# A change to a kernel

A Trainium2 kernel in raw Bass. Each change is traced through the code before it is run; then its result is given, and at the end why.

## The inputs

From the reference program:

~~~python
kernel_name = 'mk_decoder_preln_d1_seqx_r4_e66c12'
~~~

The reference program's inputs, by name, type and shape:

~~~text
x: float32 [16, 100, 512]
ctx_2048: float32 [16, 361, 512]
L0_attn_w_qkv: float32 [3072, 512]
L0_attn_w_o: float32 [512, 2048]
L0_attn_qn_g: float32 [128]
L0_attn_qn_b: float32 [128]
L0_attn_kn_g: float32 [128]
L0_attn_kn_b: float32 [128]
L0_xattn_Wq: float32 [512, 512]
L0_xattn_Wk: float32 [512, 512]
L0_xattn_Wv: float32 [512, 512]
L0_ffn_W_up: float32 [2048, 512]
L0_ffn_W_gate: float32 [2048, 512]
L0_ffn_W_down: float32 [512, 2048]
~~~

## The kernel

This version passes the check below. Parts that the changes do not touch are left out, as marked.

~~~python
from contextlib import ExitStack
import numpy as np
import concourse.bass as bass
from concourse import mybir
F32 = mybir.dt.float32
F16 = mybir.dt.float16
BF16 = mybir.dt.bfloat16
I32 = mybir.dt.int32
ALU = mybir.AluOpType
ACT = mybir.ActivationFunctionType
AX = mybir.AxisListType
NB, S, DM = 16, 100, 512
KT = DM // 128
H, HKV, D = 16, 4, 128
# ... lines 15 to 19 left out
XH, XD = 32, 16
# ... lines 21 to 24 left out
HALF = D // 2
SX = 64.0
SW = 256.0
SA = 32.0
SH = 8.0
VW = 2 * XD
NT = DM // 128
HT = XH // NT
RT = 4
NU = NT * NC // 2
# ... lines 35 to 41 stand in the diff
    cos = np.concatenate([np.cos(f), np.cos(f)], -1).astype(np.float32)
    sin = np.concatenate([-np.sin(f), np.sin(f)], -1).astype(np.float32)
    c = np.zeros((128, C_END), np.float32)
    c[:, C_ID:C_ID + 128] = np.eye(128)
    c[:S, C_COS:C_COS + D] = cos
    c[:S, C_SIN:C_SIN + D] = sin
    c[:, C_COST:C_COST + S] = cos.T
    c[:, C_SINT:C_SINT + S] = sin.T
# ... lines 50 to 55 stand in the diff
        self.eng, self.sem, self.n, self.turn, self.per = eng, sem, 0, 0, 0
    def did(self, ins):
        ins.then_inc(self.sem, 1)
        self.n += 1
    def wait(self, back=0):
        self.eng.wait_ge(self.sem, self.turn + (self.n - back))
    def chain(self, ins):
        self.did(ins)
        self.wait()
# ... lines 65 to 70 left out
def build(nc, x, wqkv, wo, wx, ctxt, wffn, gains, bcols, consts, out):
    with ExitStack() as ctx:
        def sb(name, shape, dt=F32):
            return ctx.enter_context(nc.sbuf_tensor(name, shape, dt))
        def sem(name):
            return ctx.enter_context(nc.semaphore(name))
        xres = sb("xres", [S, NB, DM])
        cst = sb("cst", [128, C_END])
        gain = sb("gain", [S, 4 * D])
        bcol = sb("bcol", [128, 4])
        stageb = sb("stageb", [128, 2 * KT * 512])
        stage = stageb[:, :].rearrange("p (t k n) -> p t k n", t=2, k=KT)
# ... lines 83 to 89 stand in the diff
        region2 = sb("region2", [128, 5 * 512])
        region3 = sb("region3", [128, H * S])
        def carver(region=arena):
            at = [0]
            def carve(shape, dt=F32):
                n = int(np.prod(shape[1:]))
                words = n * (2 if dt in (F16, BF16) else 4) // 4
# ... lines 97 to 107 left out
        wqh = carve([128, 6, KT, 512], F16)
        wql = carve([128, 6, KT, 512], F16)
        wohl = carve([128, 4, 2, 4, DM], F16)
# ... lines 111 to 113 left out
        ch = carve([128, KT, CTXP], F16)
        cl = carve([128, KT, CTXP], F16)
# ... lines 116 to 131 left out
        ah = carve([128, H, S], F16)
        al = carve([128, H, S], F16)
# ... lines 134 to 137 left out
        osum = carve([S, DM])
# ... lines 139 to 148 left out
        fh = carve([128, KT, UB * S], F16)
        fl = carve([128, KT, UB * S], F16)
        sg = [carve([128, UB * S]) for _ in range(2)]
        hd = [carve([128, UB * S]) for _ in range(2)]
        hh = [carve([128, UB * S], F16) for _ in range(2)]
        hl = [carve([128, UB * S], F16) for _ in range(2)]
        carve([128, 96])
        wf = carve([128, 12, 4, 512], BF16)
        fstages = [stage[:, 0], stage[:, 1]] + [carve([128, 4, 512]) for _ in range(2)]
# ... lines 158 to 164 stand in the diff
        stats3 = sb("stats3", [S, UB, 6])
        statc3 = sb("statc3", [S, UB, 6])
        mv3 = sb("mv3", [S, UB, 2])
        ms3 = sb("ms3", [S, UB])
        rs3 = sb("rs3", [S, UB])
        ms1 = sb("ms1", [S, 1])
        nwt = sb("nwt", [128, 3, 32])
        rs1 = sb("rs1", [S, 1])
        xn = sb("xn", [S, DM])
        xh = sb("xh", [128, KT, S], F16)
        xl = sb("xl", [128, KT, S], F16)
# ... lines 176 to 181 left out
        vv = sb("vv", [S, HKV * D])
        xn3 = [tb[:, 0], tb[:, 1], ub[:, 0], ub[:, 1]]
        wgt = [qk[:, :].rearrange("p g h s -> p (g h s)")[:, 0:1024].bitcast(BF16),
               region2[:, 0:1024].bitcast(BF16)]
        smax = sb("smax", [S, H])
        negm = sb("negm", [S, H])
        rsum = sb("rsum", [S, H])
        rinv = sb("rinv", [S, H])
        A = [ctx.enter_context(nc.psum_tensor(f"A{i}", [128, 512], F32)) for i in range(2)]
        B = [ctx.enter_context(nc.psum_tensor(f"B{i}", [128, 512], F32)) for i in range(2)]
# ... lines 192 to 204 stand in the diff
                   d_xn=1, d_zT=5, d_xlo=1, d_negm=4, d_t=5, d_u=5, d_ssq=5, d_rstd=1, d_rinv=4,
                   d_alo=4, d_x1=1, g_w=5, g_z=5, g_p=4,
                   pe_xT2=1, pe_proj=7, pe_T=4, pe_sc=6, pe_pv=4, pe_oT=2,
                   a_ctx=1, a_x2=1, a_sq2=4, a_v2=3, a_T=4, a_e=6, a_o=4, a_abs=3,
                   d_xn2=1, d_ctx=1, d_x2=1, d_ssq2=4, d_rstd2=1, d_T=4, d_on=2, d_x2out=2,
                   g_kn=4,
                   pe_xT3=4, pe_up=16, pe_dn=16, a_x3=4, a_sg=16, a_hh=16,
                   d_xn3=4, d_x3=4, d_hd=16, d_hl=16, d_y=4, pe_yT=4, a_y=1, d_yc=1)
        sig = {n: sem(n) for n in PER}
# ... lines 214 to 219 left out
        def staged(j):
            if j < 6:
                return wstage[j], ld_w[j], 16
            if j < 8:
                return ostage[j - 6], ld_w[j], 16
            if j < 10:
                return wstage[j - 8], ld_w[j - 8], 32
            return xstage[j - 10], ld_wx[j - 10], 16
        ld_ctx, g_zero, st_y = sem("ld_ctx"), sem("g_zero"), sem("st_y")
        g_ones, g_gt = sem("g_ones"), sem("g_gt")
        ld_f = [sem(f"ld_f{j}") for j in range(4)]
# ... lines 231 to 234 left out
        g_sum, d_fsc, d_tern = sem("g_sum"), sem("d_fsc"), sem("d_tern")
        T_UNITS = (2, 3, 5, 6)
        def two_ways(eng, turn, st=None, per=0):
            with eng.Fori(0, NB // 2 - 1) as i:
                if st:
                    st.begin(i, per)
                turn(i * 2, 0, 0)
                turn(i * 2 + 1, 1, 0)
            if st:
                st.end(NB // 2 - 1)
            turn(NB - 2, 0, 1)
            turn(NB - 1, 1, 2)
# ... lines 247 to 265 stand in the diff
                sp.dma_start(dst, wx[:, j]).then_inc(loaded, 16)
            def context(b):
                wait(sp, "a_ctx", b - 1, 1)
                wait(sp, "d_ctx", b - 1, 1)
                sp.dma_start(ctxs[:, :, 0:CTX], ctxt[b]).then_inc(ld_ctx, 16)
            wsum = wffn.rearrange("p (w c) k n -> p w (c k) n", w=3)
            def sixteenth(b, par):
                wait(sp, "a_abs", b - 2, 3)
                sp.dma_start(stage[:, par, 0:3], wsum[:, :, b]).then_inc(ld_f[par], 16)
            sp.wait_ge(g_zero, 1)
            context(0)
            context(1)
            wait(sp, "d_x1", NB - 1, 1)
            with sp.Fori(0, NB // 2 - 1) as i:
# ... lines 280 to 284 left out
            for n in range(12):
                if n < 2:
                    wait(sp, "a_abs", NB - 2 + n, 3)
                elif n < 4:
                    sp.wait_ge(d_tern, n - 1)
                elif n < 6:
                    wait(sp, "pe_pv", NB - 1, 4)
                else:
                    sp.wait_ge(d_tern, n - 3)
                dst, loaded, _ = fstaged(n)
                sp.dma_start(dst, wffn[:, 4 * (n % 3) + n // 3]).then_inc(loaded, 16)
            with sp.Fori(0, NB // UB) as u:
                for r in range(UB):
                    wait(sp, "d_y", u, r + 1)
                    sp.dma_start(out.rearrange("(b p) f -> p b f", b=NB)[:, u * UB + r, :],
                                 xres[:, u * UB + r, :]).then_inc(st_y, 16)
            sp.wait_ge(st_y, 16 * NB)
# ... lines 302 to 314 stand in the diff
                if j == 0:
                    wait(pool, "pe_zT", b - 1, 5)
                pool.tensor_tensor(zb[:, j], tb[:, j % 2], ub[:, j % 2], ALU.add).then_inc(sig["g_w"], 1)
            def z_of(b, j):
                wait(pool, "d_rstd", b, 1)
                wait(pool, "g_w", b, j + 1)
                r = rstd[:, 4 * j:4 * j + 4].unsqueeze(2).broadcast_to([S, 4, D])
                z = zb[:, j].rearrange("p (h d) -> p h d", h=4)
                pool.tensor_tensor(z, z, r, ALU.mult).then_inc(sig["g_z"], 1)
            def p_of(b, g):
                wait(pool, "d_rinv", b, g + 1)
                p = pr[:, g * 400:(g + 1) * 400].rearrange("p (h k) -> p h k", h=4)
                r = rinv[:, 4 * g:4 * g + 4].unsqueeze(2).broadcast_to([S, 4, S])
                pool.tensor_tensor(p, p, r, ALU.mult).then_inc(sig["g_p"], 1)
            def normed(b, par):
                wait(pool, "d_rstd2", b, 1)
                for rows, slot, lo in ((S, 3, 3 * XH), (KC, 0, 0), (KC, 1, XH), (KC, 2, 2 * XH)):
                    r = xrstd[par][0:rows, lo:lo + XH].unsqueeze(2).broadcast_to([rows, XH, XD])
# ... lines 333 to 346 left out
                        z_of(b + 1, j)
            with pool.Fori(0, NB - 1) as b:
                turn(b)
            wait(pool, "pe_qkv", NB - 1, 6)
            pool.memset(ctxs[:, :, CTX:CTXP], 0.0).then_inc(g_zero, 1)
            turn(NB - 1, last=True)
            def ones(par):
# ... lines 354 to 361 stand in the diff
            ones(1)
            def turn(b, par, end):
                if end < 2:
                    normed(b + 1, 1 - par)
                else:
                    pool.wait_ge(d_fsc, 1)
                    pool.partition_all_reduce(fsc[:, 3:6], fsc[:, 0:3], 128, bass.bass_isa.ReduceOp.add)\
                        .then_inc(g_sum, 1)
            two_ways(pool, turn)
            wait(pool, "d_x2out", NB - 1, 2)
            for n in range(3, 12):
                src, loaded, count = fstaged(n)
                pool.wait_ge(loaded, count)
                pool.wait_ge(d_tern, 3 if n < 5 else n - 1)
                pool.tensor_scalar(wgt[n % 2], src.rearrange("p k n -> p (k n)"),
                                   fsc[:, 9 + n % 3:10 + n % 3], None, ALU.is_gt).then_inc(g_gt, 1)
# ... lines 378 to 391 stand in the diff
                wait(act, "pe_xT", b, 1)
                wait(act, "pe_qkv", b - 1, 6)
                act.activation(xh[:], A[1][:, 0:KT * S].rearrange("p (k s) -> p k s", k=KT), ACT.Copy)\
                   .then_inc(sig["a_xhi"], 1)
            def square(b, j):
                wait(act, "pe_qkv", b, j + 1)
                if j >= 2:
# ... lines 399 to 402 left out
            def v_of(b):
                wait(act, "pe_qkv", b, 6)
                wait(act, "pe_av", b - 1, 4)
                act.activation(vv[:], A[1][0:S, :], ACT.Copy, scale=1.0 / (SX * SW)).then_inc(sig["a_v"], 1)
            def exps(b, g):
# ... lines 408 to 411 left out
                for h in range(4):
                    n = 4 * g + h
                    act.activation(pr[:, n * S:(n + 1) * S], C[g][0:S, h * S:(h + 1) * S], ACT.Exp,
                                   bias=negm[:, n:n + 1], scale=float(D) ** -0.5,
                                   accum_out=rsum[:, n:n + 1]).then_inc(sig["a_exp"], 1)
            def p_back(b, g):
                wait(act, "pe_pT", b, g + 1)
                wait(act, "pe_av", b - 1, g + 1)
                act.activation(pT[:, g * 400:(g + 1) * 400], B[g % 2][0:S, 0:400], ACT.Copy)\
                   .then_inc(sig["a_pT"], 1)
            def a_hi(b, g):
                wait(act, "pe_av", b, g + 1)
                wait(act, "pe_o", b - 1, 1)
                act.activation(ah[:, 4 * g:4 * g + 4, :], C[g][:, 0:400].rearrange("p (h s) -> p h s", h=4),
                               ACT.Copy, scale=SA).then_inc(sig["a_ahi"], 1)
            def ctx_hi(b):
                act.wait_ge(ld_ctx, (b + 1) * 16)
                wait(act, "pe_proj", b - 1, 7)
                act.activation(ch, ctxs, ACT.Copy, scale=SX).then_inc(sig["a_ctx"], 1)
            def x2_hi(b, bank):
                wait(act, "pe_xT2", b, 1)
                wait(act, "pe_proj", b - 1, 1)
                act.activation(xh[:], bank[:, 0:KT * S].rearrange("p (k s) -> p k s", k=KT), ACT.Copy)\
                   .then_inc(sig["a_x2"], 1)
            def keep_raw(b, n, par):
# ... lines 437 to 441 left out
                act.activation(raw[par][0:rows, slot], bank, ACT.Copy)
# ... lines 443 to 447 left out
            def values(b, c, par):
# ... lines 449 to 451 left out
                act.activation(vst[par][:, c].rearrange("p (h v) -> p h v", h=XH)[:, :, 0:XD],
                               A[(par + 4 + c) % 2][0:KC, :].rearrange("p (h d) -> p h d", h=XH), ACT.Copy,
                               scale=1.0 / (SX * SW)).then_inc(sig["a_v2"], 1)
            def keys_back(b, t):
                wait(act, "d_T", b, t + 1)
                wait(act, "pe_sc", b - 1, T_UNITS[t])
                act.activation(kT[:, t], B[0][:, 0:CTXP], ACT.Copy).then_inc(sig["a_T"], 1)
            def exp2(b, u):
# ... lines 460 to 463 left out
                act.activation(e[:, at:at + 2].rearrange("p f (r s) -> p r f s", r=RT),
                               Call[0:KC, :].rearrange("p (r x) -> p r x", r=RT)[:, :, 0:4 * S]
                               .rearrange("p r (f s) -> p r f s", f=2), ACT.Exp,
                               scale=float(XD) ** -0.5).then_inc(sig["a_e"], 1)
            def out_back(b, t):
                wait(act, "pe_pv", b, t + 1)
                wait(act, "pe_oT", b - 1, t // 2 + 1)
                act.activation(oT[:, t], B[1][:, 0:2 * S], ACT.Copy).then_inc(sig["a_o"], 1)
            def magnitudes(b, w, par):
                if w == 0:
                    act.wait_ge(ld_f[par], (b - par) * 8 + 16)
                act.activation(stage[:, par, w], stage[:, par, w], ACT.Abs, accum_out=asum[:, w, b, :])\
                   .then_inc(sig["a_abs"], 1)
            def x3_hi(u, r, bank):
                wait(act, "pe_xT3", u, r + 1)
                wait(act, "pe_up", u - 1, 16)
# ... lines 480 to 493 stand in the diff
                    exps(b, g)
                    square(b + 1, g)
                p_back(b, 0)
                square(b + 1, 4)
                for g in range(1, 4):
                    p_back(b, g)
                for g in range(4):
# ... lines 501 to 508 left out
            for j in range(10, 13):
                w_hi(j)
# ... lines 511 to 586 left out
            def silu(u, e):
# ... lines 588 to 592 left out
                act.activation(sg[e % 2], C[2 * (e % 2)][:, 0:UB * S], ACT.Silu, scale=fsc[:, 6:7])\
                   .then_inc(sig["a_sg"], 1)
            def hidden_hi(u, e):
# ... lines 596 to 600 left out
                act.activation(hh[e % 2], hd[e % 2], ACT.Copy).then_inc(sig["a_hh"], 1)
            def unit(u, last=False):
                silu(u, 0)
                for e in range(ET):
# ... lines 605 to 607 left out
                    if e == ET - 2 and not last:
                        x3_hi(u + 1, 0, C[0])
                        x3_hi(u + 1, 1, C[1])
                if not last:
                    x3_hi(u + 1, 2, C[0])
                    x3_hi(u + 1, 3, C[1])
                wait(act, "pe_dn", u, 16)
                wait(act, "pe_yT", u - 1, 4)
                for k in range(2):
                    ins = act.activation(yT[:, k], A[k][:, 0:UB * S], ACT.Copy)
# ... lines 618 to 624 left out
        def _(dve):
            credit(dve, "d")
            st = Steps(dve, d_step)
            def rsqrt(y, v, n, p=S):
                a, c = nwt[0:p, 0, 0:n], nwt[0:p, 1, 0:n]
                st.chain(dve.tensor_scalar(y.bitcast(I32), v.bitcast(I32), 1, None, ALU.logical_shift_right))
                st.chain(dve.tensor_scalar(y.bitcast(I32), y.bitcast(I32), -1, 0x5f3759df, ALU.mult, ALU.add))
                for step in range(3):
                    st.chain(dve.scalar_tensor_tensor(a, y, -0.5, y, ALU.mult, ALU.mult))
                    st.chain(dve.tensor_tensor(c, a, v, ALU.mult))
                    ins = dve.scalar_tensor_tensor(y, c, 1.5, y, ALU.add, ALU.mult)
                    if step < 2:
                        st.chain(ins)
                return ins
            def row_stats(b, var):
                st.chain(dve.bn_stats(stats[:], xres[:, b, :]))
                st.did(dve.tensor_copy(statc[:], stats[:]))
                st.chain(dve.bn_aggr(mv[:], stats[:]))
                st.did(dve.tensor_scalar(var, mv[:, 1:2], EPS_LN, SX ** -2, ALU.add, ALU.mult))
            def normed(b, rs):
                wait(dve, "pe_xT", b - 1, 1)
                dve.tensor_scalar(xn[:], xres[:, b, :], mv[:, 0:1], rs, ALU.subtract, ALU.mult)\
                   .then_inc(sig["d_xn"], 1)
            def x_lo(b):
                wait(dve, "a_xhi", b, 1)
                wait(dve, "pe_qkv", b - 1, 6)
                dve.tensor_tensor(xl[:], A[1][:, 0:KT * S].rearrange("p (k s) -> p k s", k=KT), xh[:],
                                  ALU.subtract).then_inc(sig["d_xlo"], 1)
            def proj(b, j):
                wait(dve, "pe_qkv", b, j + 1)
                wait(dve, "a_sq", b, j + 1)
                if j >= 2:
                    wait(dve, "g_w", b, j - 1)
                else:
                    wait(dve, "g_w", b - 1, 4 + j)
                which = 0 if j == 0 else 1
                bank = A[j % 2][0:S, :].rearrange("p (h d) -> p h d", h=4)
                t = tb[:, j % 2].rearrange("p (h d) -> p h d", h=4)
                u = ub[:, j % 2].rearrange("p (h d) -> p h d", h=4)
                def table(tab, lo, hi):
                    return tab[:, which, lo:hi].unsqueeze(1).broadcast_to([S, 4, hi - lo])
                dve.tensor_tensor(t, bank, table(ropeA, 0, D), ALU.mult).then_inc(sig["d_t"], 1)
                st.did(dve.tensor_tensor(u[:, :, 0:HALF], bank[:, :, HALF:D], table(ropeB, 0, HALF), ALU.mult))
                dve.tensor_tensor(u[:, :, HALF:D], bank[:, :, 0:HALF], table(ropeB, HALF, D), ALU.mult)\
                   .then_inc(sig["d_u"], 1)
                if j == 0:
                    wait(dve, "d_rstd", b - 1, 1)
                dve.tensor_reduce(ssq[:, 4 * j:4 * j + 4], sq[:, j % 2].rearrange("p (h d) -> p h d", h=4),
                                  AX.X, ALU.add).then_inc(sig["d_ssq"], 1)
            def head_norm(b):
                wait(dve, "d_ssq", b, 5)
                st.chain(dve.tensor_scalar(ssq[:, 0:20], ssq[:, 0:20], 1.0 / D, EPS_LN * (SX * SW) ** 2,
                                           ALU.mult, ALU.add))
# ... lines 678 to 680 left out
            def z_back(b, g):
# ... lines 682 to 684 left out
                c = ropeC[:, 0 if g == 0 else 1, :].unsqueeze(1).broadcast_to([128, 4, S])
                dve.tensor_tensor(qk[:, g], B[g % 2][:, 0:400].rearrange("p (h s) -> p h s", h=4), c,
                                  ALU.add).then_inc(sig["d_zT"], 1)
            def row_max(b, pair):
                bank = [c[0:S, 0:400].rearrange("p (h k) -> p h k", h=4) for c in C]
                for g in pair:
                    wait(dve, "pe_s", b, g + 1)
                    mask = cst[0:S, C_MASK:C_MASK + S].unsqueeze(1).broadcast_to([S, REP, S])
                    st.did(dve.tensor_tensor(bank[g], bank[g], mask, ALU.add))
                if pair[0] == 0:
                    wait(dve, "a_exp", b - 1, 16)
                for g in pair:
                    st.wait(back=1)
                    st.did(dve.tensor_reduce(smax[:, 4 * g:4 * g + 4], bank[g], AX.X, ALU.max))
                for g in pair:
                    st.wait(back=pair[1] - g)
                    dve.tensor_scalar(negm[:, 4 * g:4 * g + 4], smax[:, 4 * g:4 * g + 4], -float(D) ** -0.5, None,
# ... lines 702 to 707 left out
            def a_lo(b, g):
                wait(dve, "a_ahi", b, g + 1)
                dve.scalar_tensor_tensor(al[:, 4 * g:4 * g + 4, :],
                                         C[g][:, 0:400].rearrange("p (h s) -> p h s", h=4), SA,
                                         ah[:, 4 * g:4 * g + 4, :], ALU.mult, ALU.subtract)\
                   .then_inc(sig["d_alo"], 1)
            def add_attn(b):
                wait(dve, "pe_o", b, 1)
                dve.scalar_tensor_tensor(xres[:, b, :], A[0][0:S, :], 1.0 / (SA * SW), xres[:, b, :],
                                         ALU.mult, ALU.add).then_inc(sig["d_x1"], 1)
            def ctx_lo(b):
                wait(dve, "a_ctx", b, 1)
                wait(dve, "pe_proj", b - 1, 7)
                dve.scalar_tensor_tensor(cl.rearrange("p k n -> p (k n)"), ctxs.rearrange("p k n -> p (k n)"), SX,
                                         ch.rearrange("p k n -> p (k n)"), ALU.mult, ALU.subtract)\
                   .then_inc(sig["d_ctx"], 1)
            def row_stats2(b):
                st.chain(dve.bn_stats(stats[:], xres[:, b, :]))
                st.did(dve.tensor_copy(statc[:], stats[:]))
                st.chain(dve.bn_aggr(mv[:], stats[:]))
                st.did(dve.tensor_scalar(xssq[0:S, 128:129], mv[:, 1:2], EPS_LN, SX ** -2, ALU.add, ALU.mult))
            def normed2(b, rs):
                wait(dve, "pe_xT2", b - 1, 1)
                dve.tensor_scalar(xn[:], xres[:, b, :], mv[:, 0:1], rs, ALU.subtract, ALU.mult)\
                   .then_inc(sig["d_xn2"], 1)
            def x2_lo(b, bank):
                wait(dve, "a_x2", b, 1)
                wait(dve, "pe_proj", b - 1, 1)
                dve.tensor_tensor(xl[:], bank[:, 0:KT * S].rearrange("p (k s) -> p k s", k=KT), xh[:],
                                  ALU.subtract).then_inc(sig["d_x2"], 1)
            def square_sums(b, n):
# ... lines 739 to 742 left out
                dve.tensor_reduce(xssq[0:rows, slot * XH:(slot + 1) * XH],
                                  xsq[0:rows, n % 2].rearrange("p (h d) -> p h d", h=XH), AX.X, ALU.add)\
                   .then_inc(sig["d_ssq2"], 1)
            def rms_start(b, par):
# ... lines 747 to 749 left out
                st.chain(dve.tensor_scalar(xssq[:, 0:128], xssq[:, 0:128], 1.0 / XD,
                                           EPS_RMS * (SX * SW) ** 2, ALU.mult, ALU.add))
                y = xrstd[par].bitcast(I32)
                st.chain(dve.tensor_scalar(y, xssq.bitcast(I32), 1, None, ALU.logical_shift_right))
                st.did(dve.tensor_scalar(y, y, -1, 0x5f3759df, ALU.mult, ALU.add))
            def rms_step(par, last=False):
# ... lines 756 to 758 left out
                st.chain(dve.scalar_tensor_tensor(a, y, -0.5, y, ALU.mult, ALU.mult))
                st.chain(dve.tensor_tensor(c, a, xssq, ALU.mult))
                ins = dve.scalar_tensor_tensor(y, c, 1.5, y, ALU.add, ALU.mult)
# ... lines 762 to 765 left out
            def queries_back(b, t):
                wait(dve, "pe_T", b, t + 1)
                wait(dve, "pe_sc", b - 1, T_UNITS[t])
                q = B[0][:, CTXP:CTXP + S].unsqueeze(1).broadcast_to([128, 2, S])
                parity = cst[:, C_PAR:C_PAR + 2].unsqueeze(2).broadcast_to([128, 2, S])
                dve.tensor_tensor(qm[:, t], q, parity, ALU.mult).then_inc(sig["d_T"], 1)
            def scales3():
                dve.wait_ge(g_sum, 1)
                st.chain(dve.tensor_scalar(fsc[:, 3:6], fsc[:, 3:6], 1.0 / (FE * DM), 1e-8, ALU.mult, ALU.add))
# ... lines 775 to 777 left out
                st.chain(dve.reciprocal(fsc[:, 7:8], fsc[:, 3:4]))
                st.did(dve.tensor_scalar(fsc[:, 7:8], fsc[:, 7:8], 1.0 / (SX * SH), None, ALU.mult))
                st.chain(dve.tensor_tensor(fsc[:, 8:9], fsc[:, 3:4], fsc[:, 4:5], ALU.mult))
                st.chain(dve.scalar_tensor_tensor(fsc[:, 8:9], fsc[:, 8:9], SH, fsc[:, 5:6], ALU.mult, ALU.mult))
            def ternary(n):
                src, loaded, count = fstaged(n)
                dve.wait_ge(loaded, count)
                w = src.rearrange("p k n -> p (k n)")
                if n < 3:
                    if n > 0:
                        dve.wait_ge(d_tern, n)
                    st.chain(dve.tensor_scalar(wgt[0], w, fsc[:, 9 + n % 3:10 + n % 3], None, ALU.is_gt))
                else:
                    dve.wait_ge(g_gt, n - 2)
                dve.scalar_tensor_tensor(wf[:, n].rearrange("p k n -> p (k n)"), w, fsc[:, 12 + n % 3:13 + n % 3],
                                         wgt[0 if n < 3 else n % 2], ALU.is_lt, ALU.subtract).then_inc(d_tern, 1)
            def row_stats3(u, rows):
                for r in rows:
                    st.did(dve.bn_stats(stats3[:, r], xres[:, u * UB + r, :]))
            def row_scales3():
# ... lines 798 to 802 left out
                st.chain(dve.tensor_scalar(ms3[:], mv3[:, :, 1], EPS_LN, SX ** -2, ALU.add, ALU.mult))
                st.chain(rsqrt(rs3[:], ms3[:], UB))
            def normed3(u, r):
                wait(dve, "pe_xT3", u - 1, 4)
                dve.tensor_scalar(xn3[r], xres[:, u * UB + r, :], mv3[:, r, 0:1], rs3[:, r:r + 1],
                                  ALU.subtract, ALU.mult).then_inc(sig["d_xn3"], 1)
            def x3_lo(u, r, bank):
                wait(dve, "a_x3", u, r + 1)
                wait(dve, "pe_up", u - 1, 16)
                dve.tensor_tensor(fl[:, :, r * S:(r + 1) * S],
                                  bank[:, 0:KT * S].rearrange("p (k s) -> p k s", k=KT),
                                  fh[:, :, r * S:(r + 1) * S], ALU.subtract).then_inc(sig["d_x3"], 1)
            def add_cross(b, half):
                wait(dve, "pe_oT", b, half + 1)
                o = B[0][0:S, :].rearrange("p (h v) -> p h v", h=XH // 2)
                inv = oinv[:, half * 16:half * 16 + 16]
                new = osum[:, half * 256:half * 256 + 256]
                st.chain(dve.reciprocal(inv, o[:, :, XD]))
                dve.tensor_tensor(new.rearrange("p (h d) -> p h d", h=XH // 2), o[:, :, 0:XD],
                                  inv.unsqueeze(2).broadcast_to([S, XH // 2, XD]), ALU.mult).then_inc(sig["d_on"], 1)
                wait(dve, "d_on", b, half + 1)
                old = xres[:, b, half * 256:half * 256 + 256]
                dve.tensor_tensor(old, new, old, ALU.add).then_inc(sig["d_x2out"], 1)
            dve.wait_ge(ld_x0, 16)
            row_stats(0, ms1[:])
# ... lines 828 to 834 stand in the diff
                dve.tensor_tensor(ropeB[:, w], gain[:, (g + 1) * D:(g + 2) * D], cst[0:S, C_SIN:C_SIN + D],
                                  ALU.mult).then_inc(d_tab, 1)
                st.chain(dve.tensor_scalar(ropeC[:, w], cst[:, C_COST:C_COST + S], bcol[:, g:g + 1], None, ALU.mult))
# ... lines 838 to 851 stand in the diff
                dve.scalar_tensor_tensor(dst.rearrange("p k n -> p (k n)"),
# ... lines 853 to 878 stand in the diff
                if first:
                    w_lo(8)
                for g in range(4):
                    proj(b + 1, g)
                    sums(b, g)
                    if first and g == 1:
                        w_lo(9)
# ... lines 886 to 888 left out
                proj(b + 1, 4)
# ... lines 890 to 896 left out
                    a_lo(b, g)
                for g in range(4):
                    z_back(b + 1, g)
                    if g == 1 and not last:
                        x_lo(b + 2)
                add_attn(b)
                z_back(b + 1, 4)
# ... lines 904 to 909 stand in the diff
            st.end(NB - 3)
            turn(NB - 2, last=True)
            b = NB - 1
            row_max(b, (0, 1))
            w_lo(11)
            w_lo(12)
            x2_lo(0, A[0])
# ... lines 917 to 921 left out
            st.chain(dve.memset(xssq, 1.0))
# ... lines 923 to 939 left out
            def turn(b, par, end):
# ... lines 941 to 948 left out
                else:
                    wait(dve, "a_abs", NB - 1, 3)
                    dve.tensor_reduce(fsc[:, 0:3], asum[:, :, :, 0], AX.X, ALU.add).then_inc(d_fsc, 1)
# ... lines 952 to 992 left out
            def hidden(u, e):
# ... lines 994 to 1000 left out
                dve.scalar_tensor_tensor(hd[e % 2], C[2 * (e % 2) + 1][:, 0:UB * S], fsc[:, 7:8], sg[e % 2],
                                         ALU.mult, ALU.mult).then_inc(sig["d_hd"], 1)
            def hidden_lo(u, e):
# ... lines 1004 to 1008 left out
                dve.tensor_tensor(hl[e % 2], hd[e % 2], hh[e % 2], ALU.subtract).then_inc(sig["d_hl"], 1)
            def add_ffn(u):
                for r in range(UB):
                    wait(dve, "pe_yT", u, r + 1)
                    dve.scalar_tensor_tensor(xres[:, u * UB + r, :], (A + B)[r][0:S, :], fsc[0:S, 8:9],
                                             xres[:, u * UB + r, :], ALU.mult, ALU.add).then_inc(sig["d_y"], 1)
            def unit(u, first=False, last=False):
# ... lines 1016 to 1018 left out
                for e in range(ET):
# ... lines 1020 to 1031 left out
                    elif e == ET - 2 and not last:
                        x3_lo(u + 1, 0, C[0])
                        x3_lo(u + 1, 1, C[1])
                if not last:
                    x3_lo(u + 1, 2, C[0])
                    x3_lo(u + 1, 3, C[1])
# ... lines 1038 to 1044 left out
            unit(0, first=True)
            with dve.Fori(0, NB // UB - 2) as i:
                st.begin(i, 21)
                unit(i + 1)
            st.end(NB // UB - 2)
            unit(NB // UB - 1, last=True)
            add_ffn(NB // UB - 1)
        @block.tensor
# ... lines 1053 to 1058 stand in the diff
                for k in range(KT):
                    ins = pe.transpose(A[1][:, k * S:(k + 1) * S], xn[:, k * 128:(k + 1) * 128], ident[0:S, 0:S])
                ins.then_inc(sig["pe_xT"], 1)
            def project(b, j):
                if j == 0:
                    wait(pe, "a_xhi", b, 1)
                    wait(pe, "d_xlo", b, 1)
                    wait(pe, "d_x1", b - 2, 1)
                elif j >= 2:
                    wait(pe, "a_sq", b, j - 1)
                    wait(pe, "d_t", b, j - 1)
                    wait(pe, "d_u", b, j - 1)
                n = 0
                for xp, wp in ((xh, wqh), (xh, wql), (xl, wqh)):
                    for k in range(KT):
                        ins = pe.matmul(A[j % 2][0:S, :], xp[:, k, :], wp[:, j, k, :], start=(n == 0), stop=(n == 11))
                        n += 1
                ins.then_inc(sig["pe_qkv"], 1)
            def z_turn(b, g):
# ... lines 1078 to 1082 left out
                for h in range(4):
                    ins = pe.transpose(B[g % 2][:, h * S:(h + 1) * S], zb[:, g, h * D:(h + 1) * D], ident[0:S, 0:S])
                ins.then_inc(sig["pe_zT"], 1)
            def scores(b, g):
                wait(pe, "d_zT", b, g + 2)
                wait(pe, "d_alo", b - 1, g + 1)
                bank = C[g][0:S, 0:400]
# ... lines 1090 to 1101 left out
                    ins = pe.transpose(B[g % 2][0:S, h * S:(h + 1) * S], pr[:, n * S:(n + 1) * S], ident[0:S, 0:S])
                ins.then_inc(sig["pe_pT"], 1)
            def attend(b, g):
                wait(pe, "a_pT", b, g + 1)
                if g == 0:
                    wait(pe, "a_v", b, 1)
                pe.matmul(C[g][:, 0:400], vv[:, g * D:(g + 1) * D], pT[:, g * 400:(g + 1) * 400],
# ... lines 1109 to 1116 stand in the diff
                    wait(pe, "a_ahi", b, g + 1)
                    wait(pe, "d_alo", b, g + 1)
                    for h in range(4 * g, 4 * g + 4):
                        for ap, part in ((ah, 0), (ah, 1), (al, 0)):
                            ins = pe.matmul(A[0][0:S, :], ap[:, h, :], wohl[:, g, part, h % 4, :], start=(n == 0), stop=(n == 47))
                            n += 1
                ins.then_inc(sig["pe_o"], 1)
# ... lines 1124 to 1159 left out
            def scores2(b, u):
# ... lines 1161 to 1167 left out
                for f in range(2):
                    t, c = divmod(2 * u + f, NC)
                    for r in range(RT):
                        ins = pe.matmul(C[r][0:KC, f * 2 * S:(f + 1) * 2 * S],
# ... lines 1172 to 1189 left out
            def out_turn(b, half):
                wait(pe, "a_o", b, 2 * half + 2)
                for n in range(4):
                    ins = pe.transpose(B[0][0:S, n * 128:(n + 1) * 128],
                                       oT[:, 2 * half + n // 2, (n % 2) * S:(n % 2 + 1) * S], ident)
                ins.then_inc(sig["pe_oT"], 1)
            def x3_turn(u, r, bank):
                wait(pe, "d_xn3", u, r + 1)
                if r >= 2:
                    wait(pe, "d_x3", u, r - 1)
# ... lines 1200 to 1212 stand in the diff
                for j in range(4):
                    project(b + 1, j)
                p_turn(b, 0)
                project(b + 1, 4)
                p_turn(b, 1)
                attend(b, 0)
                p_turn(b, 2)
# ... lines 1220 to 1223 left out
                project(b + 1, 5)
# ... lines 1225 to 1235 left out
                turn(b)
            turn(NB - 2, last=True)
            b = NB - 1
            scores(b, 0)
            scores(b, 1)
            wait(pe, "d_x1", b - 1, 1)
            wait(pe, "a_v", b, 1)
# ... lines 1243 to 1250 stand in the diff
            p_turn(b, 1)
            attend(b, 0)
            p_turn(b, 2)
            attend(b, 1)
            project2(0, 2, 0)
            p_turn(b, 3)
            attend(b, 2)
# ... lines 1258 to 1333 left out
            def up_gate(u, e, first=False):
# ... lines 1335 to 1340 left out
                for half in range(2):
                    n = 0
                    for part in (fh, fl):
                        for k in range(KT):
                            ins = pe.matmul(C[2 * (e % 2) + half][:, 0:UB * S],
                                            wf[:, 3 * (e // 4) + half, k, (e % 4) * 128:(e % 4 + 1) * 128],
# ... lines 1347 to 1368 left out
            def unit(u, first=False, last=False):
# ... lines 1370 to 1372 left out
                for e in range(ET):
                    if e + 1 < ET:
                        up_gate(u, e + 1, first)
                    if not last and e == ET - 2:
                        wait(pe, "d_hd", u, ET - 1)
                        x3_turn(u + 1, 0, C[0])
                        x3_turn(u + 1, 1, C[1])
                    elif not last and e == ET - 1:
                        x3_turn(u + 1, 2, C[0])
                        x3_turn(u + 1, 3, C[1])
# ... lines 1383 to 1389 left out
            unit(NB // UB - 1, last=True)
            y_turn(NB // UB - 1)
def kernel(**inputs):
    import concourse.bacc as _bacc
    from concourse import mybir as _mybir
    from concourse.bass_utils import run_bass_kernel_spmd as _run
    f = {k: np.asarray(v) for k, v in inputs.items()}
# ... lines 1397 to 1404 stand in the diff
    wx = wx.reshape(128, KT, 3, 512).transpose(0, 2, 1, 3)
    ctxt = f["ctx_2048"].transpose(0, 2, 1).reshape(NB, KT, 128, CTX).transpose(0, 2, 1, 3)
    updown = [tiles(f["L0_ffn_" + n]).reshape(128, KT, 4, 512).transpose(0, 2, 1, 3) for n in ("W_up", "W_gate")]
    wffn = np.concatenate(updown + [tiles(f["L0_ffn_W_down"]).reshape(128, 4, 4, DM)], 1)
    swap = lambda a: np.concatenate([a[HALF:], a[:HALF]])
    gq, gk, bq, bk = (f["L0_attn_" + n] for n in ("qn_g", "kn_g", "qn_b", "kn_b"))
    gains = np.broadcast_to(np.concatenate([gq, swap(gq), gk, swap(gk)]), (S, 4 * D))
    bcols = np.stack([bq, swap(bq), bk, swap(bk)], 1)
    arrays = {
        "x": f["x"].reshape(NB * S, DM), "wqkv": wqkv, "wo": wo, "wx": wx, "ctxt": ctxt, "wffn": wffn, "gains": gains, "bcols": bcols,
        "consts": constants(),
    }
    arrays = {f"in_{n}": np.ascontiguousarray(a) for n, a in arrays.items()}
    nc = _bacc.Bacc("TRN2", target_bir_lowering=False, num_devices=1)
    args = [nc.dram_tensor(n, a.shape, _mybir.dt.from_np(a.dtype), kind="ExternalInput").ap() for n, a in arrays.items()]
    out = nc.dram_tensor("out_x", (NB * S, DM), F32, kind="ExternalOutput").ap()
    build(nc, *args, out)
    r = _run(nc, [arrays], core_ids=[0])
    return r.results[0]["out_x"].reshape(NB, S, DM)
~~~

## The check

Each version is built for the chip and then run in the instruction-level simulator with its race detector on. The run must end, and the outputs must be finite and agree with the reference within bounds. A version can fail by a data race, a semaphore race, a deadlock, NaN or inf, wrong values, a read of memory that it has not written, or a refusal by the build. The simulator fills memory that was never written with NaN and refuses most reads of bytes that still belong to an earlier tile.

## Change 1, to the kernel above

~~~diff
--- before.py
+++ after.py
@@ -35,7 +35,7 @@
 UB = 4
 ET = FE // 128
 TERNARY_AT = (0, 1, 2, 4, 5, 7, 8, 9, 11)
-C_ID, C_COS, C_SIN, C_COST, C_SINT, C_MASK, C_ONE, C_PAR, C_END = 0, 128, 256, 384, 484, 584, 684, 687, 689
+C_ID, C_COS, C_SIN, C_COST, C_SINT, C_MASK, C_ONE, C_PAR, C_CEN, C_END = 0, 128, 256, 384, 484, 584, 684, 687, 689, 817
 def constants():
     inv = (np.float32(1.0) / np.float32(ROPE_BASE) ** (np.arange(0, D, 2, dtype=np.float32) / np.float32(D))).astype(np.float32)
     f = np.outer(np.arange(S, dtype=np.float32), inv).astype(np.float32)
@@ -50,6 +50,7 @@
     c[:S, C_MASK:C_MASK + S] = np.where(np.triu(np.ones((S, S)), 1) > 0, np.float32(-1e30), np.float32(0))
     c[:KC, C_ONE:C_ONE + NC] = (np.arange(CTXP) < CTX).reshape(NC, KC).T
     c[:, C_PAR:C_PAR + 2] = (np.arange(128) // XD % 2)[:, None] == np.arange(2)
+    c[:, C_CEN:C_CEN + D] = np.eye(D) - 1.0 / D
     return c
 class Steps:
     def __init__(self, eng, sem):
@@ -83,7 +84,6 @@
         ropeA = sb("ropeA", [S, 2, D])
         ropeB = sb("ropeB", [S, 2, D])
         ropeC = sb("ropeC", [128, 2, S])
-        wmean = sb("wmean", [128, 5, KT * 4])
         wxh = sb("wxh", [128, 3, KT, 512], F16)
         wxl = sb("wxl", [128, 3, KT, 512], F16)
         arena = sb("arena", [128, 20480])
@@ -158,7 +158,6 @@
         yT = region3[:, :].rearrange("p (k s) -> p k s", k=KT)
         asum = sb("asum", [128, 3, NB, 1])
         fsc = sb("fsc", [128, 16])
-        idh = sb("idh", [128, 128], F16)
         statc = sb("statc", [S, 6])
         stats = sb("stats", [S, 6])
         mv = sb("mv", [S, 2])
@@ -192,13 +191,13 @@
         Call = ctx.enter_context(nc.psum_tensor("C", [128, 4 * 512], F32))
         C = [Call[:, i * 512:(i + 1) * 512] for i in range(4)]
         ld_c = sem("ld_c")
+        ld_g = sem("ld_g")
         ld_x0 = sem("ld_x0")
         ld_x = sem("ld_x")
         ld_w = [sem(f"ld_w{j}") for j in range(8)]
         ld_wx = [sem(f"ld_wx{j}") for j in range(3)]
-        g_setup = sem("g_setup")
         d_tab = sem("d_tab")
-        d_wmean, g_wcen, a_whi, d_wlo = sem("d_wmean"), sem("g_wcen"), sem("a_whi"), sem("d_wlo")
+        pe_cen, a_cen, d_cen, a_whi, d_wlo = sem("pe_cen"), sem("a_cen"), sem("d_cen"), sem("a_whi"), sem("d_wlo")
         d_step = sem("d_step")
         PER = dict(pe_xT=1, pe_qkv=6, pe_zT=5, pe_s=4, pe_pT=4, pe_av=4, pe_o=1,
                    a_xhi=1, a_sq=5, a_v=1, a_exp=16, a_pT=4, a_ahi=4,
@@ -247,19 +246,20 @@
         block = ctx.enter_context(nc.Block())
         @block.sync
         def _(sp):
-            sp.dma_start(cst[:], consts).then_inc(ld_c, 16)
-            sp.dma_start(gain[:], gains).then_inc(ld_c, 16)
-            sp.dma_start(bcol[:], bcols).then_inc(ld_c, 16)
             xt = x.rearrange("(b p) f -> p b f", b=NB)
             sp.dma_start(xres[:, 0, :], xt[:, 0, :]).then_inc(ld_x0, 16)
+            sp.dma_start(cst[:], consts).then_inc(ld_c, 16)
             for j in range(10):
                 if j >= 8:
-                    sp.wait_ge(a_whi, j - 7)
-                    sp.wait_ge(d_wlo, j - 7)
+                    sp.wait_ge(pe_cen, 2 * (j - 7))
                 dst, loaded, _ = staged(j)
                 sp.dma_start(dst, wqkv[:, j] if j < 6 else wo[:, j - 6]).then_inc(loaded, 16)
+                if j == 0:
+                    sp.dma_start(gain[:], gains).then_inc(ld_g, 16)
+                    sp.dma_start(bcol[:], bcols).then_inc(ld_g, 16)
                 if j == 5:
-                    sp.dma_start(xres[:, 1:NB, :], xt[:, 1:NB, :]).then_inc(ld_x, 16)
+                    sp.dma_start(xres[:, 1:3, :], xt[:, 1:3, :]).then_inc(ld_x, 16)
+            sp.dma_start(xres[:, 3:NB, :], xt[:, 3:NB, :]).then_inc(ld_x, 16)
             wait(sp, "pe_qkv", NB - 1, 6)
             for j in range(3):
                 dst, loaded, _ = staged(10 + j)
@@ -302,13 +302,6 @@
         @block.gpsimd
         def _(pool):
             credit(pool, "g")
-            pool.wait_ge(ld_c, 48)
-            pool.tensor_copy(idh[:], cst[:, C_ID:C_ID + 128]).then_inc(g_setup, 1)
-            for j in range(5):
-                pool.wait_ge(d_wmean, j + 1)
-                w = staged(j)[0].rearrange("p k (h d) -> p (k h) d", h=4)
-                pool.tensor_tensor(w, w, wmean[:, j].unsqueeze(2).broadcast_to([128, KT * 4, D]),
-                                   ALU.subtract).then_inc(g_wcen, 1)
             def w_of(b, j):
                 wait(pool, "d_t", b, j + 1)
                 wait(pool, "d_u", b, j + 1)
@@ -354,8 +347,8 @@
                 one = cst[0:KC, C_ONE:C_ONE + NC].unsqueeze(2).unsqueeze(3).broadcast_to([KC, NC, XH, XD])
                 pool.tensor_copy(vst[par].rearrange("p c (h v) -> p c h v", h=XH)[:, :, :, XD:VW], one)\
                     .then_inc(g_ones, 1)
-            pool.wait_ge(a_whi, 13)
-            pool.wait_ge(d_wlo, 13)
+            pool.wait_ge(a_whi, 8)
+            pool.wait_ge(d_wlo, 8)
             ones(0)
             normed(0, 0)
             wait(pool, "pe_o", NB - 1, 1)
@@ -378,14 +371,18 @@
         @block.scalar
         def _(act):
             credit(act, "a")
+            def w_centred(j, half):
+                act.wait_ge(pe_cen, 2 * j + half + 1)
+                act.activation(wqh[:, j, 2 * half:2 * half + 2],
+                               Call[:, half * 1024:half * 1024 + 1024].rearrange("p (k n) -> p k n", k=2),
+                               ACT.Copy, scale=SW).then_inc(a_cen, 1)
             def w_hi(j):
                 src, loaded, n = staged(j)
-                if j < 5:
-                    act.wait_ge(g_wcen, j + 1)
-                else:
-                    act.wait_ge(loaded, n)
-                if 6 <= j < 10:
-                    act.wait_ge(d_wlo, j - 3)
+                act.wait_ge(loaded, n)
+                if 6 <= j < 9:
+                    act.wait_ge(pe_cen, 2 * (j - 3))
+                if j == 9:
+                    act.wait_ge(d_wlo, 1)
                 dst = wqh[:, j] if j < 6 else wohl[:, j - 6, 0] if j < 10 else wxh[:, j - 10]
                 act.activation(dst, src, ACT.Copy, scale=SW).then_inc(a_whi, 1)
             def x_hi(b):
@@ -480,14 +477,18 @@
                 act.activation(fh[:, :, r * S:(r + 1) * S], bank[:, 0:KT * S].rearrange("p (k s) -> p k s", k=KT),
                                ACT.Copy).then_inc(sig["a_x3"], 1)
             x_hi(0)
-            for j in range(3):
-                w_hi(j)
+            for half in range(2):
+                w_centred(0, half)
             for j in range(5):
+                if j < 4:
+                    for half in range(2):
+                        w_centred(j + 1, half)
+                else:
+                    w_hi(5)
                 square(0, j)
-                w_hi(j + 3)
             v_of(0)
             x_hi(1)
-            for j in range(8, 10):
+            for j in range(6, 10):
                 w_hi(j)
             def turn(b, last=False):
                 for g in range(4):
@@ -828,7 +829,9 @@
             st.wait()
             st.chain(rsqrt(rs1[:], ms1[:], 1))
             normed(0, rs1[:, 0:1])
-            dve.wait_ge(ld_c, 48)
+            x_lo(0)
+            dve.wait_ge(ld_c, 16)
+            dve.wait_ge(ld_g, 32)
             for w, g in ((0, 2), (1, 0)):
                 dve.tensor_tensor(ropeA[:, w], gain[:, g * D:(g + 1) * D], cst[0:S, C_COS:C_COS + D],
                                   ALU.mult).then_inc(d_tab, 1)
@@ -838,14 +841,14 @@
                 dve.scalar_tensor_tensor(ropeC[:, w], cst[:, C_SINT:C_SINT + S], bcol[:, g + 1:g + 2],
                                          ropeC[:, w], ALU.mult, ALU.add).then_inc(d_tab, 1)
             dve.wait_ge(d_tab, 6)
-            def w_mean(j):
-                src, loaded, n = staged(j)
-                dve.wait_ge(loaded, n)
-                st.chain(dve.tensor_reduce(wmean[:, j], src.rearrange("p k (h d) -> p (k h) d", h=4),
-                                           AX.X, ALU.add))
-                dve.tensor_scalar(wmean[:, j], wmean[:, j], 1.0 / D, None, ALU.mult).then_inc(d_wmean, 1)
+            def w_centred_lo(j, half):
+                dve.wait_ge(a_cen, 2 * j + half + 1)
+                dve.scalar_tensor_tensor(wql[:, j, 2 * half:2 * half + 2].rearrange("p k n -> p (k n)"),
+                                         Call[:, half * 1024:half * 1024 + 1024], SW,
+                                         wqh[:, j, 2 * half:2 * half + 2].rearrange("p k n -> p (k n)"),
+                                         ALU.mult, ALU.subtract).then_inc(d_cen, 1)
             def w_lo(j):
-                dve.wait_ge(a_whi, j + 1)
+                dve.wait_ge(a_whi, j - 4)
                 dst, hi = (wql[:, j], wqh[:, j]) if j < 6 else (
                     wohl[:, j - 6, 1], wohl[:, j - 6, 0]) if j < 10 else (
                     wxl[:, j - 10], wxh[:, j - 10])
@@ -853,26 +856,24 @@
                                          staged(j)[0].rearrange("p k n -> p (k n)"), SW,
                                          hi.rearrange("p k n -> p (k n)"), ALU.mult, ALU.subtract)\
                    .then_inc(d_wlo, 1)
-            w_mean(0)
-            x_lo(0)
-            w_mean(1)
-            for j in range(2, 5):
-                w_mean(j)
-                w_lo(j - 2)
-            proj(0, 0)
-            for j in range(3, 6):
-                w_lo(j)
-                proj(0, j - 2)
-            proj(0, 4)
+            for half in range(2):
+                w_centred_lo(0, half)
+            for j in range(5):
+                if j < 4:
+                    for half in range(2):
+                        w_centred_lo(j + 1, half)
+                else:
+                    w_lo(5)
+                proj(0, j)
             dve.wait_ge(ld_x, 16)
             row_stats(1, ssq[:, 20:21])
             head_norm(0)
             normed(1, rstd[:, 20:21])
-            w_lo(6)
             x_lo(1)
-            w_lo(7)
             for g in range(5):
                 z_back(0, g)
+                if g == 1 or g == 3:
+                    w_lo(6 + g // 2)
             def turn(b, first=False, last=False):
                 row_max(b, (0, 1))
                 row_max(b, (2, 3))
@@ -904,6 +905,7 @@
                 if last:
                     w_lo(10)
             turn(0, first=True)
+            dve.wait_ge(ld_x, 32)
             with dve.Fori(0, NB - 3) as i:
                 st.begin(i, 28)
                 turn(i + 1)
@@ -1053,6 +1055,17 @@
         def _(pe):
             credit(pe, "p")
             ident = cst[0:128, C_ID:C_ID + 128]
+            def centre(j):
+                src, loaded, n = staged(j)
+                pe.wait_ge(loaded, n)
+                for half in range(2):
+                    if j > 0:
+                        pe.wait_ge(d_cen, 2 * (j - 1) + half + 1)
+                    for k in (2 * half, 2 * half + 1):
+                        for h in range(4):
+                            ins = pe.matmul(C[k][:, h * D:(h + 1) * D], src[:, h, k * 128:(k + 1) * 128],
+                                            cst[:, C_CEN:C_CEN + D], start=True, stop=True)
+                    ins.then_inc(pe_cen, 1)
             def x_turn(b):
                 wait(pe, "d_xn", b, 1)
                 wait(pe, "a_v", b - 1, 1)
@@ -1109,8 +1122,8 @@
                           start=True, stop=True).then_inc(sig["pe_av"], 1)
             def project_out(b, between=None):
                 n = 0
-                pe.wait_ge(a_whi, 10)
-                pe.wait_ge(d_wlo, 10)
+                pe.wait_ge(a_whi, 5)
+                pe.wait_ge(d_wlo, 5)
                 for g in range(4):
                     if between and g > 0:
                         between(g - 1)
@@ -1200,13 +1213,18 @@
                 for k in range(KT):
                     ins = pe.transpose(bank[:, k * S:(k + 1) * S], xn3[r][:, k * 128:(k + 1) * 128], ident[0:S, 0:S])
                 ins.then_inc(sig["pe_xT3"], 1)
-            pe.wait_ge(ld_c, 48)
-            pe.wait_ge(g_setup, 1)
+            pe.wait_ge(ld_c, 16)
             x_turn(0)
-            for j in range(6):
-                pe.wait_ge(a_whi, j + 1)
-                pe.wait_ge(d_wlo, j + 1)
+            centre(0)
+            for j in range(5):
+                if j < 4:
+                    centre(j + 1)
+                pe.wait_ge(a_cen, 2 * j + 2)
+                pe.wait_ge(d_cen, 2 * j + 2)
                 project(0, j)
+            pe.wait_ge(a_whi, 1)
+            pe.wait_ge(d_wlo, 1)
+            project(0, 5)
             def turn(b, last=False):
                 for g in range(4):
                     scores(b, g)
@@ -1243,8 +1261,8 @@
             x2_turn(0, A[0])
             scores(b, 2)
             scores(b, 3)
-            pe.wait_ge(a_whi, 13)
-            pe.wait_ge(d_wlo, 13)
+            pe.wait_ge(a_whi, 8)
+            pe.wait_ge(d_wlo, 8)
             project2(0, 0, 0)
             project2(0, 1, 0)
             p_turn(b, 0)
@@ -1397,8 +1415,8 @@
     tiles = lambda w: w.T.reshape(w.shape[1] // 128, 128, w.shape[0]).transpose(1, 0, 2)
     wqkv = f["L0_attn_w_qkv"]
     q, k, v = wqkv[:H * D], wqkv[H * D:(H + HKV) * D], wqkv[(H + HKV) * D:]
-    wqkv = tiles(np.concatenate([k, q, v]))
-    wqkv = wqkv.reshape(128, KT, 6, 512).transpose(0, 2, 1, 3)
+    heads = np.concatenate([k, q]).reshape(5, 4, D, DM).transpose(2, 0, 1, 3)
+    wqkv = np.concatenate([heads, tiles(v)[:, None]], 1)
     wo = tiles(f["L0_attn_w_o"]).reshape(128, 4, 4, DM)
     wkv = np.concatenate([f["L0_xattn_Wk"], f["L0_xattn_Wv"]])
     wx = tiles(np.concatenate([f["L0_xattn_Wq"], wkv[0::2], wkv[1::2]]))
~~~

### Trace

1. The diff in order.
 - Constants: `C_CEN` at 689..817, filled with `np.eye(D) - 1.0 / D`; `cst` grows by 128 words.
 - Buffers: `wmean` (80 words) and `idh` (64 words) go.
 - Semaphores: `g_setup`, `d_wmean`, `g_wcen` go; `ld_g`, `pe_cen`, `a_cen`, `d_cen` come.
 - SP: x row 0 loads first, gains/bcols on `ld_g`, slots 8 and 9 wait on `pe_cen`, x splits into 1:3 and 3:NB.
 - Pool: identity copy and centring go; waits 13 become 8.
 - ACT: `w_centred` reads `Call`, writes `wqh`; `w_hi` keeps j = 5..12.
 - DVE: `w_centred_lo` writes `wql`; `w_lo` waits `j - 4`.
 - PE: `centre(j)` writes C banks; projections wait `a_cen`, `d_cen`.
 - Host: heads laid out `[D, 5, 4, DM]`.

2. Space. `cst` +512 bytes per partition, minus 320 and 256 bytes: net -64. No growth.

3. Host layout. `concatenate([k, q])` has 512+2048 = 2560 rows; reshape (5,4,128,512), transpose (2,0,1,3) gives [128 d, 5, 4 h, 512 m]. `tiles(v)` is [128, KT, 512]; `[:, None]` gives [128,1,4,512]. Axis-1 concatenation gives [128,6,4,512], the shape that `wqkv[:, j]` needs. In numpy, k's own rows number 512 = one group, so j=0 is k as before.

4. Centring arithmetic. `src[:, h, k*128:(k+1)*128]` is lhsT [d, m], rhs is [d, d']. Output [m, d'] = sum over d of W[h d, 128k+m](I - 1/D), which is the weight minus its head mean, at columns h*128+d'. That equals the old tile `[p, k, (h d)]`. The result is fp32 data through an fp32 matmul, and scaling by SW follows. `staged(j)[0]` has shape [128, 4, 512] for j<6, so the slices fit. `w_lo` for j=5 keeps the old layout. The values agree.

5. Accumulation flags. Four groups per bank, each `start=True, stop=True`, on disjoint columns. A later start clears bits of the bank only, not data; the Trainium skill (PSUM) says the data stays. Each group is one matmul, so nothing is lost. Output is 128 columns, in one bank.

6. C bank order. Half 0 is C[0], C[1], half 1 is C[2], C[3]. `centre(j)` half waits `d_cen >= 2(j-1)+half+1`. DVE's lo for (j-1, half) increments after its `a_cen >= 2(j-1)+half+1`, so ACT has also read. DVE increments in order: (0,0)=1, (0,1)=2, (1,0)=3. The wait for centre(1) half 0 is 1. Correct. The next user of C after centre(4) is `scores(0, g)`, PE; readers of C were ACT and DVE by `a_cen 10`, `d_cen 10`, and PE waited both at j=4 (2*4+2 = 10). Closed.

7. Does ACT reading collide with DVE reading? DVE waits `a_cen` of the same half. ACT may then read half 1 while DVE reads half 0: banks 2,3 against 0,1. ACT's next read of half 0 needs `pe_cen` 3, which needs `d_cen` 1. PE writes half 0 of j+1 while others read half 1. Distinct banks.

8. PE order: `x_turn(0)`, centre(0), centre(1), then waits `a_cen`/`d_cen` 2, project(0,0). Centre(1) half 1 needs `d_cen` 2, from (0,1), which DVE does after `x_lo(0)`. ACT: x_hi(0) needs `pe_xT`, then centred(0). ACT then: centred(1,*), square(0,0) needing pe_qkv 1. DVE: lo(1,*), proj(0,0). PE centre(2) half 0 needs `d_cen` 3, from lo(1,0), before proj(0,0). Then waits 4, project(0,1), then centre(3): `d_cen` 5 from lo(2,0), which follows proj(0,0). proj(0,0) needs pe_qkv 1 and a_sq 1, both already possible. Project(0,2) waits a_sq 1, d_t 1, d_u 1: reachable. Project(0,3) needs a_sq 2 after centred(3)... centre(4) needs d_cen 7 from lo(3,0), after proj(0,1), which needs pe_qkv 2; issued. Project(0,4) needs a_sq 3, d_t 3: square(0,2) follows centred(3,*); fine.

9. The tail: ACT j=4 does w_hi(5) then square(0,4); w_hi(5) waits only for its load. DVE w_lo(5) waits a_whi 1. PE waits 1 and 1 then project(0,5), which needs a_sq 4 and d_t 4, from j=3. No loop. Does square or proj wait on Pool? proj j≥2 waits g_w j-1; Pool's w_of now has no gate but d_t/d_u. Pool's first lines are `credit` and the prologue; w_of waits on d_t.

10. A question: Pool formerly waited `ld_c`; does it still read `cst` before the load? `ones` reads it after `a_whi 8`, long after. But the ordering must be transitive: a_whi 8 follows x_hi(0) following PE's `ld_c` wait. Closed. DVE `row_max` reads the mask after `ld_c` 16. `idh`: the printed lines show no other use; some lines are left out, and a remaining use would be a Python error. The previous PE wait `g_setup` hints at one use, yet every visible transpose takes `ident`; the left-out lines cannot be judged.

11. SP slots. j=8 reuses wstage[0], waits `pe_cen` 2: both halves of centre(0) have read it. j=9: 4, centre(1). PE is the only reader of slots 0 and 1. Increments sit on the last matmul of each half, and matmuls complete in order. w_hi(8) waits ld_w[0] >= 32. The dst overlap: hidden aliases? Do wstage/ostage share memory with wqh, C-independent arena parts? ACT's waits point at it: w_hi(6..8) writes `wohl[:, j-6, 0]` after `pe_cen 2*(j-3)`, i.e. 6, 8, 10: centres 2, 3, 4 done. So wohl[:,0..2] overlies wstage 2..4. Formerly the wait was `d_wlo j-3` = 3..6, for j=6..9: wlo of slots 2..5. j=9 now waits `d_wlo 1`, w_lo(5). Slot 5 readers are ACT w_hi(5) (earlier on the same queue, finished since w_lo waits on a_whi) and DVE. The mapping matches exactly. w_lo(6) writes wohl part 1 after a_whi 2, which followed the same wait.

12. ld_w[2..5] waits by PE for src: `pe.wait_ge(loaded, n)` with n=16. Slots 0/1: ld_w[0] goes 16 then 32, and the second DMA is issued only after pe_cen 2, after that wait passed. Fine. `ld_c` carries one DMA; `ld_g` carries two and only full 32 is waited.

13. `ld_x` carries two DMAs: 1:3 and 3:NB. DVE waits `ld_x 16`, then reads row 1. Both DMAs are issued by SP; the second is issued after j=8 and j=9, with no wait on the first's completion. The engines' +1s of the second could fill 16 before the first has fully landed. The Trainium skill (DMA engines) says two in-flight DMAs sharing a semaphore let a wait pass early. Is the second ordered behind anything that implies the first? SP before it waits only `pe_cen 4`, which depends on weight loads 0, 1 and x row 0, not on `ld_x`. PE's centre(1) does not touch rows 1:3.

14. So the wait `dve.wait_ge(ld_x, 16)` can be met by increments of different DMAs: increments 1..16 from the first, or a mix. Could DVE's wait be reached only before the second is issued? DVE gets there after proj(0,4), well after pe_cen 4; SP issues the second with no reference to DVE's wait. Nothing orders them. This is a semaphore race by construction, independent of which transfer wins. Does the passing code share semaphores likewise? Old `ld_c` had three DMAs but waited the total 48. New `ld_g` waits the total 32. `ld_w` reuse is gated. `ld_f` uses waits (a_abs b-2) before reissue. `ld_ctx`: context(0), context(1) issued; the second waits `a_ctx 1`? `wait(sp, "a_ctx", b - 1, 1)` for b=1 asks a_ctx of turn 0, which needs ld_ctx 16. Gated. So the kernel everywhere else keeps partial waits ordered; `ld_x` is the exception. 

15. DVE reads on the way: row_stats(1) after ld_x 16; row 2 in turn(0); rows 3+ after `ld_x 32`, the full total. Only the first wait is exposed. PE, ACT and Pool do not read rows 3+ directly; xn comes from DVE.

16. Other places. `x_lo(0)` moved before `ld_c` needs only a_xhi. w_lo(6), w_lo(7) need a_whi 2, 3: ACT after x_hi(1), which needs PE x_turn(1), from DVE normed(1) already issued. ACT w_hi(8) waits pe_cen 10, w_hi(9) d_wlo 1: met. w_lo(8) in turn(0) waits 4, w_lo(12) waits 8: ten-to-twelve counts match 5..12. Project_out waits 5 = j 5..9. No deadlock found.

17. Weighing. Values, banks, aliases and queue orders trace clean. The one fault is the 16-wait on `ld_x` with two unordered DMAs on it. Same-queue issue gives no completion order, so the race detector is forecast to report a semaphore race there; the corresponding row read could also appear as a data race, but the wait is met first.

Verdict before the run: it fails with a semaphore race (chance of passing: 12 in 100).

### Result

The version failed with a semaphore race.

~~~text
SemaphoreRace: DVE (I-1770) waits for semaphore $103 ld_x >= 16, which can be met by SP (I-62) (incremented it to 16) and also by SP (I-69) (incremented it to 32): on hardware the wait may pass after either.
~~~

## Trying a fix

Steps 13 and 14 found this: DVE's wait `ld_x >= 16` (I-1770) can be met by SP's I-62, rows 1:3, or by I-69, rows 3:NB. A wait on SP between the two issues must order the second increment after the counted one.

~~~diff
--- before.py
+++ after.py
@@ -260,4 +260,5 @@
                 if j == 5:
                     sp.dma_start(xres[:, 1:3, :], xt[:, 1:3, :]).then_inc(ld_x, 16)
+            sp.wait_ge(ld_x, 16)
             sp.dma_start(xres[:, 3:NB, :], xt[:, 3:NB, :]).then_inc(ld_x, 16)
             wait(sp, "pe_qkv", NB - 1, 6)
~~~

SP now issues the 3:NB load only after the full 16 of the 1:3 load, so DVE's 16 can only mean rows 1 and 2, and 32 means all rows. The 1:3 load waits on nothing later in SP's order, so no cycle arises. No buffer or semaphore is added. The remaining risk is a second fault in the regrouped weight setup or in left-out lines, which the first race may have hidden. Chance of passing: 87 in 100.

The patched version passed the check.

The pass bears out the semaphore race on `ld_x` and shows no second fault in the simulator; the patched version was not run on a chip. The patch cures the race but adds more order than needed: a semaphore for each load would let the two x loads overlap. So "must order" is too strong. In the forecast "32 means all rows" should read rows 1 to 15, since row 0 loads on `ld_x0`.

## Why change 1 failed

The Trainium skill's DMA page gives the deciding rule: when two DMAs in flight share a semaphore, a wait for one DMA's count can pass before that DMA has fully landed. The kernel before the change had one DMA on `ld_x`, so 16 was its whole count.

For SP-issued DMAs the page also says that a 100-partition tile uses 10 engines and that the sequencer posts the other 6 increments at once. Two such DMAs give 12 early, so four engine completions suffice. A chip could therefore read row 1 before it has landed (not run).

The trace in hindsight. The forecast before the change was run was right, and by the right cause; steps 13 and 14 decided it. One clause of step 8 is wrong and does not bear on the verdict: the `a_sq` 2 that `project(0, 3)` needs comes from `square(0, 1)`, which ACT runs after `w_centred(2, ...)` and before `w_centred(3, ...)`, not after the latter. Two more clauses are wrong without effect on the verdict. In step 9, `w_of` is gated by more than `d_t` and `d_u`: at `j == 0` it also waits for `pe_zT` of turn `b - 1`. In step 12, PE waits for `ld_w[2]` to `ld_w[4]` only, since `centre` is called for j = 0 to 4; ACT waits for `ld_w[5]` in `w_hi(5)`. The slot overlap of `wohl` and the staging area in step 11 was inferred from wait counts, since the carving lines are left out; row 2 being read in `turn(0)` in step 15 also rests on left-out lines. The pass of the patched version settles, for the simulator, the open doubt of step 10 about a remaining use of `idh`, as well as the C bank handoffs and the wait counts, all of which it keeps unchanged.

To carry over. When one DMA is split in two, check each wait on its semaphore: a wait for less than the total is safe only if the later DMA's increments are ordered after that wait, or after the increments that it counts. Otherwise add such an order, wait for the total, or give each part its own semaphore.
